# A change to a kernel

A Trainium2 kernel in raw Bass. Each change is traced through the code before it is run; then its result is given, and at the end why.

## The inputs

From the reference program:

~~~python
kernel_name = 'mk_perceiver_d2_seqx_r2_d7f2dc'
~~~

The reference program's inputs, by name, type and shape:

~~~text
x: float32 [1, 512, 512]
ctx_1024: float32 [1, 8192, 512]
mask_S2_ik0: int32 [8192]
L0_xattn_qkv_w: float32 [1536, 512]
L0_xattn_proj_w: float32 [512, 512]
L0_xattn_proj_b: float32 [512]
L0_attn_sin: float32 [2048, 32]
L0_attn_cos: float32 [2048, 32]
L0_attn_decay: float32 [16, 2, 1]
L0_attn_Wq: float32 [512, 512]
L0_attn_Wv: float32 [512, 512]
L0_attn_Wo: float32 [512, 512]
L0_attn_Wg: float32 [512, 512]
L0_attn_ln_g: float32 [512]
L0_attn_ln_b: float32 [512]
L0_ffn_w_gate: float32 [1536, 512]
L0_ffn_w_up: float32 [1536, 512]
L0_ffn_w_down: float32 [512, 1536]
L1_xattn_Wq: float32 [512, 512]
L1_xattn_Wkv: float32 [64, 512]
L1_xattn_Wc: float32 [512, 512]
L1_attn_W_in: float32 [2320, 512]
L1_attn_conv_w: float32 [1280, 4]
L1_attn_conv_b: float32 [1280]
L1_attn_dt_bias: float32 [16]
L1_attn_A_log: float32 [16]
L1_attn_D: float32 [16]
L1_attn_norm_w: float32 [1024]
L1_attn_W_out: float32 [512, 1024]
L1_ffn_w1: float32 [2048, 512]
L1_ffn_conv_w: float32 [2048, 1, 3]
L1_ffn_conv_b: float32 [2048]
L1_ffn_w2: float32 [512, 2048]
~~~

## The kernel

This version passes the check below. Parts that the changes do not touch are left out, as marked.

~~~python
from contextlib import ExitStack
import concourse.bass as bass
from concourse import mybir
F32 = mybir.dt.float32
F16 = mybir.dt.float16
BF16 = mybir.dt.bfloat16
I32 = mybir.dt.int32
U32 = mybir.dt.uint32
ALU = mybir.AluOpType
ACT = mybir.ActivationFunctionType
AX = mybir.AxisListType
RMAX = bass.bass_isa.ReduceOp.max
RADD = bass.bass_isa.ReduceOp.add
P = 128
D = 512
DT = D // P
N = 512
NT = N // P
M = 8192
MT = M // P
CH = 4
NCH = MT // CH
PAIRS = NCH // 2
EPS = 1e-5
ROUND = 12582912.0
FF0 = 1536
F0T = FF0 // P
QB = 32
ATT_H = 16
DH = D // ATT_H
SSM_H = 16
SSM_P = 64
SSM_I = SSM_H * SSM_P
SSM_N = 128
CONV = SSM_I + 2 * SSM_N
CVT = CONV // P
IT = SSM_I // P
PROJ = 2 * SSM_I + 2 * SSM_N + SSM_H
FF1 = 2048
F1T = FF1 // P
NEG = -1e30
Q_SCALE = float(D // 8) ** -0.5
def layout(v, np):
    def arr(name):
        return np.asarray(v[name])
    def blocks32(w):
        o, i = w.shape
        return w.reshape(o // QB, QB, i // P, P // QB, QB).transpose(3, 1, 2, 0, 4).reshape(P, (i // P) * o)
    def columns(x):
        return x.reshape(-1, P).T
# ... lines 51 to 54 left out
    out = {
# ... lines 56 to 68 left out
        "Wk1T": np.tile(wkv[:DH].T, (1, P // DH)), "Wv1T": wkv[DH:].T,
# ... lines 70 to 80 left out
def perceiver_kernel(nc, a, out):
    ctx = ExitStack()
    with ctx:
        def sb(name, shape, dt):
            return ctx.enter_context(nc.sbuf_tensor(name, shape, dt))
        def sem(name):
            return ctx.enter_context(nc.semaphore(name))
        X = sb("X", [P, NT, D], F32)
        XN = sb("XN", [P, NT, D], F32)
        XT = sb("XT", [P, DT, N], F32)
        IDENT = sb("IDENT", [P, P], F32)
        ONES = sb("ONES", [P, P], F32)
        MEANW = sb("MEANW", [P, P], F32)
        UPPER = sb("UPPER", [P, P], F32)
        IDENTB = sb("IDENTB", [P, P], BF16)
        FUTUREB = sb("FUTUREB", [P, P], BF16)
        ZROW = sb("ZROW", [1, D], F16)
        MASKI = sb("MASKI", [P, MT], I32)
        MASK = sb("MASK", [P, MT], F32)
        W_RECIP = sb("W_RECIP", [P, 8], F32)
        W_MEAN = sb("W_MEAN", [P, 2], F32)
        MASKC = sb("MASKC", [P, 2, CH], F32)
        EPSC = sb("EPSC", [P, 1], F32)
        STATS = sb("STATS", [P, NT, 6], F32)
        MV = sb("MV", [P, NT, 2], F32)
        STD = sb("STD", [P, NT], F32)
        RSTD = sb("RSTD", [P, NT], F32)
        COLS = sb("COLS", [P, 64], F32)
        SM = sb("SM", [P, 64], F32)
        arena = sb("arena", [P, 178 * 256], F32)
        PS = ctx.enter_context(nc.psum_tensor("PS", [P, 8, 512], F32))
        def view(at, shape, dt=F32):
            size = 2 if dt in (F16, BF16) else 4
            n = 1
            for s in shape:
                n *= s
            v = arena[:, at // 4:(at + n * size) // 4]
            if dt != F32:
                v = v.bitcast(dt)
            if len(shape) == 1:
                return v
            if len(shape) == 2:
                return v.rearrange("p (a b) -> p a b", a=shape[0])
            return v.rearrange("p (a b c) -> p a b c", a=shape[0], b=shape[1])
        K = 1024
        def marks(*names):
            return {name: n + 1 for n, name in enumerate(names)}
        PE_MARK = marks("s0_close", "s0_den", "s1_mean", "s1_var", "s4_dt_psum", "s5_row_psum", "s5_col_psum")
        DVE_MARK = marks("s0_mask", "s1_rstd", "w_scale", "s3_memidx", "s4_dtb", "s4_dta", "s5_xinv", "s5_row", "s5_amb2")
        ACT_MARK = marks("s1_std", "s4_softplus", "s4_rms")
        POOL_MARK = marks("s0_primed", "const_ready", "s1_wall", "s3_primed", "s3_iota", "s4_pad", "s5_pad", "s5_amb")
        pe_marks = sem("pe_marks")
        dve_marks = sem("dve_marks")
        act_marks = sem("act_marks")
        pool_marks = sem("pool_marks")
        w_in = {i: sem(f"w_in{i}") for i in (0, 1, 3, 4, 5)}
        raw_in = [sem(f"raw_in{i}") for i in range(4)]
        small_in = sem("small_in")
        x_in = sem("x_in")
        mask_in = sem("mask_in")
        bias_in = sem("bias_in")
        x_done = sem("x_done")
        out_psum = sem("out_psum")
        ln_stats = sem("ln_stats")
        ln_var = sem("ln_var")
        ln_std = sem("ln_std")
        ln_rstd = sem("ln_rstd")
        ln_xn = sem("ln_xn")
        xt_psum = sem("xt_psum")
        xt_ready = sem("xt_ready")
        dve_order = sem("dve_order")
        settled = sem("settled")
        act_order = sem("act_order")
        pool_order = sem("pool_order")
        def settle(eng):
            eng.sem_inc(settled, 1)
        def layernorm_dve(dve, stage, link, finish=True):
            if stage:
                dve.wait_ge(x_done, NT * stage)
            for t in range(NT):
                dve.bn_stats(STATS[:, t, :], X[:, t, :]).then_inc(ln_stats, 1)
            dve.wait_ge(ln_stats, NT * (stage + 1))
            for t in range(NT):
                dve.bn_aggr(MV[:, t, :], STATS[:, t, :]).then_inc(ln_var, 1)
            dve.wait_ge(ln_std, stage + 1)
            dve.reciprocal(RSTD[:, :], STD[:, :]).then_inc(ln_rstd, 1)
            dve.wait_ge(ln_rstd, stage + 1)
            for t in range(NT):
                ins = dve.tensor_scalar(XN[:, t, :], X[:, t, :], MV[:, t, 0:1], RSTD[:, t:t + 1],
                                        ALU.subtract, ALU.mult)
                if finish:
                    ins.then_inc(ln_xn, 1)
                else:
                    ins.then_inc(dve_order, 1)
                    link.add(1)
        def layernorm_act(act, stage):
            act.wait_ge(ln_var, NT * (stage + 1))
            act.activation(STD[:, :], MV[:, :, 1], ACT.Sqrt, bias=EPSC[:, 0:1]).then_inc(ln_std, 1)
        def transpose_x_pe(pe, stage):
            pe.wait_ge(ln_xn, NT * (stage + 1))
            for c in range(DT):
                for t in range(NT):
                    ins = pe.transpose(PS[:, c, t * P:(t + 1) * P], XN[:, t, c * P:(c + 1) * P], IDENT[:, :])
                ins.then_inc(xt_psum, 1)
        def transpose_x_act(act, stage):
            for c in range(DT):
                act.wait_ge(xt_psum, DT * stage + c + 1)
                act.copy(XT[:, c, :], PS[:, c, :]).then_inc(xt_ready, 1)
        class Order:
            def __init__(self, eng, s):
                self.eng, self.s, self.n = eng, s, 0
            def add(self, n):
                self.n += n
            def __call__(self, ins):
                self.n += 1
                ins.then_inc(self.s, 1)
                self.eng.wait_ge(self.s, self.n)
            def note(self, ins):
                self.n += 1
                ins.then_inc(self.s, 1)
            def wait(self):
                self.eng.wait_ge(self.s, self.n)
        ST = view(0, [MT, N])
        CR = view(128 * K, [2, CH, 512])
        CHI = view(144 * K, [2, CH, 512], F16)
        CLO = view(152 * K, [2, CH, 512], F16)
        QHI = view(160 * K, [DT, N], F16)
        QLO = view(164 * K, [DT, N], F16)
        PHI = view(160 * K, [CH, N], F16)
        PLO = view(172 * K, [CH, N], F16)
        PSUMS = view(164 * K, [N])
        RUNMAX = view(168 * K, [N])
        COLMAX = view(170 * K, [N])
        WQ = view(0, [DT, D])
        WK = view(8 * K, [DT, D])
        WQK = view(16 * K, [DT, D])
        WVT = XN
        PROJT = XT
        O = view(0, [NT, D])
        Z = view(8 * K, [DT, D])
        BIAS = view(16 * K, [D])
        s0_wqk_psum = sem("s0_wqk_psum")
        s0_wqk = sem("s0_wqk")
        s0_q_psum = sem("s0_q_psum")
        s0_q_hi = sem("s0_q_hi")
        s0_q_lo = sem("s0_q_lo")
        s0_chunk = [sem("s0_chunk0"), sem("s0_chunk1")]
        s0_hi = sem("s0_hi")
        s0_lo = sem("s0_lo")
        s0_scores = sem("s0_scores")
        s0_max = sem("s0_max")
        s0_copied = sem("s0_copied")
        s0_colmax = sem("s0_colmax")
        s0_row = [sem("s0_row0"), sem("s0_row1")]
        s0_shift = sem("s0_shift")
        s0_exp = sem("s0_exp")
        s0_p_hi = sem("s0_p_hi")
        s0_p_lo = sem("s0_p_lo")
        s0_sum = sem("s0_sum")
        s0_c_hi = sem("s0_c_hi")
        s0_c_lo = sem("s0_c_lo")
        s0_pv = sem("s0_pv")
        s0_maskc = sem("s0_maskc")
        s0_o = sem("s0_o")
        s0_z_psum = sem("s0_z_psum")
        s0_z = sem("s0_z")
        ctxT = a["ctxT"]
        ctx_rows = a["ctx"].rearrange("(k j p) c -> k p j c", j=CH, p=P)
        BANKS = 8
        AHEAD_SPLIT = 2
        AHEAD_TILES = CH + 1
        AHEAD_BANK = BANKS
        def s0_sp(sp):
            sp.dma_start(WQ, a["wq0"].rearrange("(t p) c -> p t c", p=P)).then_inc(w_in[0], 16)
            sp.dma_start(WK, a["wk0"].rearrange("(t p) c -> p t c", p=P)).then_inc(w_in[0], 16)
            sp.dma_start(MASKI[:, :], a["mask"]).then_inc(mask_in, 16)
            sp.wait_ge(pool_marks, POOL_MARK["s0_primed"])
            with sp.Fori(0, PAIRS) as i:
                for b in range(2):
                    sp.wait_ge(s0_hi, i * 2 + b + 1)
                    sp.wait_ge(s0_lo, i * 2 + b + 1)
                    sp.dma_start(CR[:, b], a["ctxT"][i * 2 + b]).then_inc(s0_chunk[b], 16)
            sp.dma_start(WVT[:, :, :], a["wvT0"].rearrange("(t p) c -> p t c", p=P)).then_inc(w_in[0], 16)
            sp.dma_start(PROJT[:, :, :], a["projT0"].rearrange("(t p) c -> p t c", p=P)).then_inc(w_in[0], 16)
            sp.wait_ge(s0_hi, NCH + AHEAD_SPLIT)
            sp.wait_ge(s0_lo, NCH + AHEAD_SPLIT)
            with sp.Fori(0, PAIRS) as i:
                for b in range(2):
                    sp.wait_ge(s0_c_hi, (i * 2 + b) * CH + 1)
                    sp.wait_ge(s0_c_lo, (i * 2 + b) * CH + 1)
                    sp.dma_start(CR[:, b], ctx_rows[i * 2 + b]).then_inc(s0_row[b], 16)
            sp.wait_ge(pe_marks, PE_MARK["s0_close"])
            sp.dma_start(BIAS, a["projb0"].partition_broadcast(P)).then_inc(bias_in, 16)
            s1_loads(sp)
            s2_loads(sp)
        def setup_pool(pool, link):
            link(pool.memset(IDENT[:, :], 0.0))
            link(pool.affine_select(out=IDENT[:, :], in_=IDENT[:, :], compare_op=ALU.not_equal, fill=1.0,
                                    base=0, pattern=[[-1, P]], channel_multiplier=1))
            link(pool.memset(ONES[:, :], 1.0))
            link(pool.affine_select(out=UPPER[:, :], in_=ONES[:, :], compare_op=ALU.is_ge, fill=0.0,
                                    base=0, pattern=[[1, P]], channel_multiplier=-1))
            link(pool.tensor_copy(IDENTB[:, :], IDENT[:, :]))
            link(pool.memset(FUTUREB[:, :], 0.0))
            link(pool.affine_select(out=FUTUREB[:, :], in_=FUTUREB[:, :], compare_op=ALU.is_ge, fill=NEG,
                                    base=0, pattern=[[1, P]], channel_multiplier=-1))
            link(pool.memset(MEANW[:, :], 1.0 / D))
            link(pool.memset(EPSC[:, :], EPS))
            link(pool.memset(ZROW[:, :], 0.0))
            pool.sem_inc(s0_hi, AHEAD_SPLIT)
            pool.sem_inc(s0_lo, AHEAD_SPLIT)
            for s in (s0_scores, s0_c_hi, s0_c_lo, s0_pv):
                pool.sem_inc(s, AHEAD_TILES)
            pool.sem_inc(s0_copied, AHEAD_BANK)
            pool.sem_inc(pool_marks, 1)
            pool.sem_inc(pool_marks, 1)
        def s0_pool(pool, link):
            with pool.Fori(0, PAIRS) as i:
                for b in range(2):
                    c = i * 2 + b
                    pool.wait_ge(s0_chunk[b], i * 16 + 16)
                    pool.wait_ge(s0_scores, c * CH + 1)
                    pool.tensor_scalar(CHI[:, b], CR[:, b], 1.0, 0.0, ALU.mult, ALU.add).then_inc(s0_hi, 1)
                    pool.wait_ge(s0_hi, c + 1 + AHEAD_SPLIT)
                    pool.tensor_tensor(CLO[:, b], CR[:, b], CHI[:, b], ALU.subtract).then_inc(s0_lo, 1)
            pool.wait_ge(s0_max, MT + 1)
            link(pool.partition_all_reduce(COLMAX, RUNMAX, P, RMAX))
            pool.wait_ge(s0_copied, MT + AHEAD_BANK)
            pool.wait_ge(dve_marks, DVE_MARK["s0_mask"])
            with pool.Fori(0, PAIRS) as i:
                for b in range(2):
                    c = i * 2 + b
                    for j in range(CH):
                        pool.tensor_tensor(ST[:, c * CH + j, :], ST[:, c * CH + j, :], COLMAX,
                                           ALU.subtract).then_inc(s0_shift, 1)
                        if j == 0:
                            pool.wait_ge(s0_row[b], i * 16 + 16)
                            pool.wait_ge(s0_maskc, c + 1)
                            pool.wait_ge(s0_pv, c * CH + 1)
                        pool.tensor_scalar(CHI[:, b, j, :], CR[:, b, j, :], MASKC[:, b, j:j + 1], 0.0,
                                           ALU.mult, ALU.add).then_inc(s0_c_hi, 1)
        def s0_act(act, link):
            layernorm_act(act, 0)
            for c in range(DT):
                act.wait_ge(s0_wqk_psum, c + 1)
                act.copy(WQK[:, c, :], PS[:, 4 + c, :]).then_inc(s0_wqk, 1)
            transpose_x_act(act, 0)
            for c in range(DT):
                act.wait_ge(s0_q_psum, c + 1)
                act.activation(QHI[:, c, :], PS[:, c, :], ACT.Copy, scale=Q_SCALE).then_inc(s0_q_hi, 1)
            with act.Fori(0, PAIRS) as i:
                for b in range(2):
                    for j in range(CH):
                        k = (i * 2 + b) * CH + j
                        act.wait_ge(s0_scores, k + 1 + AHEAD_TILES)
                        act.activation(ST[:, k, :], PS[:, b * CH + j, :], ACT.Copy).then_inc(s0_copied, 1)
            with act.Fori(0, PAIRS) as i:
                for b in range(2):
                    c = i * 2 + b
                    for j in range(CH):
                        k = c * CH + j
                        act.wait_ge(s0_shift, k + 1)
                        act.activation(ST[:, k, :], ST[:, k, :], ACT.Exp).then_inc(s0_exp, 1)
                        act.wait_ge(s0_exp, k + 1)
                        act.wait_ge(s0_pv, k + 2)
                        settle(act)
                        act.copy(PHI[:, j, :], ST[:, k, :]).then_inc(s0_p_hi, 1)
            for c in range(DT):
                act.wait_ge(s0_z_psum, c + 1)
                act.copy(Z[:, c, :], PS[:, 4 + c, :]).then_inc(s0_z, 1)
                if c:
                    add_round(act, c - 1)
        def s0_dve(dve, link):
            layernorm_dve(dve, 0, link)
            dve.wait_ge(mask_in, 16)
            dve.tensor_scalar(MASK[:, :], MASKI[:, :], 0.0, None, ALU.not_equal).then_inc(dve_marks, 1)
            for c in range(DT):
                dve.wait_ge(s0_q_hi, c + 1)
                dve.scalar_tensor_tensor(out=QLO[:, c, :], in0=PS[:, c, :], scalar=Q_SCALE, in1=QHI[:, c, :],
                                         op0=ALU.mult, op1=ALU.subtract).then_inc(s0_q_lo, 1)
            dve.memset(RUNMAX, -3.0e38).then_inc(s0_max, 1)
            with dve.Fori(0, PAIRS) as i:
                for b in range(2):
                    for j in range(CH):
                        k = (i * 2 + b) * CH + j
                        dve.wait_ge(s0_copied, k + 1 + AHEAD_BANK)
                        dve.wait_ge(s0_max, k + 1)
                        dve.tensor_tensor(RUNMAX, ST[:, k, :], RUNMAX, ALU.max).then_inc(s0_max, 1)
            dve.wait_ge(dve_marks, DVE_MARK["s0_mask"])
            dve.memset(PSUMS, 0.0).then_inc(s0_sum, 1)
            with dve.Fori(0, PAIRS) as i:
                for b in range(2):
                    c = i * 2 + b
                    dve.wait_ge(s0_c_lo, c * CH + 1)
                    dve.tensor_copy(MASKC[:, b, :], MASK[:, bass.ds(c * CH, CH)]).then_inc(s0_maskc, 1)
                    dve.wait_ge(s0_maskc, c + 1)
                    dve.wait_ge(s0_pv, c * CH + 1)
                    for j in range(CH):
                        k = c * CH + j
                        dve.wait_ge(s0_c_hi, k + 1 + AHEAD_TILES)
                        dve.scalar_tensor_tensor(out=CLO[:, b, j, :], in0=CR[:, b, j, :],
                                                 scalar=MASKC[:, b, j:j + 1], in1=CHI[:, b, j, :],
                                                 op0=ALU.mult, op1=ALU.subtract).then_inc(s0_c_lo, 1)
                        dve.wait_ge(s0_p_hi, k + 1)
                        dve.wait_ge(s0_pv, k + 2)
                        dve.tensor_tensor(PLO[:, j, :], ST[:, k, :], PHI[:, j, :],
                                          ALU.subtract).then_inc(s0_p_lo, 1)
                        dve.wait_ge(s0_sum, k + 1)
                        dve.tensor_tensor(PSUMS, PSUMS, ST[:, k, :], ALU.add).then_inc(s0_sum, 1)
            dve.wait_ge(pe_marks, PE_MARK["s0_den"])
            link(dve.reciprocal(COLS[:, 0:NT], PS[:, 4, 0:NT]))
            for t in range(NT):
                dve.tensor_scalar(O[:, t, :], PS[:, t, :], COLS[:, t:t + 1], None, ALU.mult).then_inc(s0_o, 1)
            for p in range(4):
                requantise(dve, link, p)
            dve.wait_ge(bias_in, 16)
            for t in range(NT):
                link(dve.tensor_tensor(X[:, t, :], X[:, t, :], BIAS, ALU.add))
            for t in range(NT):
                dve.wait_ge(out_psum, t + 1)
                dve.tensor_tensor(X[:, t, :], PS[:, t, :], X[:, t, :], ALU.add).then_inc(x_done, 1)
        def s0_pe(pe):
            pe.wait_ge(w_in[0], 32)
            for c in range(DT):
                for d in range(DT):
                    ins = pe.matmul(PS[:, 4 + c, :], WQ[:, d, c * P:(c + 1) * P], WK[:, d, :],
                                    start=(d == 0), stop=(d == DT - 1))
                ins.then_inc(s0_wqk_psum, 1)
            transpose_x_pe(pe, 0)
            pe.wait_ge(xt_ready, DT)
            pe.wait_ge(s0_wqk, DT)
            for e in range(DT):
                for c in range(DT):
                    ins = pe.matmul(PS[:, e, :], WQK[:, c, e * P:(e + 1) * P], XT[:, c, :],
                                    start=(c == 0), stop=(c == DT - 1))
                ins.then_inc(s0_q_psum, 1)
            pe.wait_ge(s0_q_hi, DT)
            pe.wait_ge(s0_q_lo, DT)
            with pe.Fori(0, PAIRS) as i:
                for b in range(2):
                    c = i * 2 + b
                    pe.wait_ge(s0_hi, c + 1 + AHEAD_SPLIT)
                    pe.wait_ge(s0_lo, c + 1 + AHEAD_SPLIT)
                    for j in range(CH):
                        k = c * CH + j
                        pe.wait_ge(s0_copied, k + 1)
                        bank = PS[:, b * CH + j, :]
                        cols = slice(j * P, (j + 1) * P)
                        for e in range(DT):
                            pe.matmul(bank, CHI[:, b, e, cols], QHI[:, e, :], start=(e == 0), stop=False)
                            pe.matmul(bank, CHI[:, b, e, cols], QLO[:, e, :], start=False, stop=False)
                            ins = pe.matmul(bank, CLO[:, b, e, cols], QHI[:, e, :], start=False,
                                            stop=(e == DT - 1))
                        ins.then_inc(s0_scores, 1)
            pe.wait_ge(s0_copied, MT + AHEAD_BANK)
            for t in range(NT):
                pe.matmul(PS[:, t, :], ZROW[:, 0:P], ZROW[:, :], start=True, stop=False)
            with pe.Fori(0, PAIRS) as i:
                for b in range(2):
                    for j in range(CH):
                        k = (i * 2 + b) * CH + j
                        pe.wait_ge(s0_c_hi, k + 1 + AHEAD_TILES)
                        pe.wait_ge(s0_c_lo, k + 1 + AHEAD_TILES)
                        pe.wait_ge(s0_p_hi, k + 1)
                        pe.wait_ge(s0_p_lo, k + 1)
                        for t in range(NT):
                            cols = slice(t * P, (t + 1) * P)
                            pe.matmul(PS[:, t, :], PHI[:, j, cols], CHI[:, b, j, :], start=False, stop=False)
                            pe.matmul(PS[:, t, :], PHI[:, j, cols], CLO[:, b, j, :], start=False, stop=False)
                            ins = pe.matmul(PS[:, t, :], PLO[:, j, cols], CHI[:, b, j, :], start=False, stop=False)
                        ins.then_inc(s0_pv, 1)
            for t in range(NT):
                ins = pe.matmul(PS[:, t, :], ZROW[:, 0:P], ZROW[:, :], start=False, stop=True)
            ins.then_inc(pe_marks, 1)
            pe.wait_ge(s0_sum, MT + 1)
            for t in range(NT):
                ins = pe.matmul(PS[:, 4, t:t + 1], PSUMS[:, t * P:(t + 1) * P], ONES[:, 0:1], start=True, stop=True)
            ins.then_inc(pe_marks, 1)
            pe.wait_ge(w_in[0], 64)
            pe.wait_ge(s0_o, NT)
            for c in range(DT):
                for t in range(NT):
                    ins = pe.matmul(PS[:, 4 + c, :], O[:, t, c * P:(c + 1) * P], PROJT[:, t, :],
                                    start=(t == 0), stop=(t == NT - 1))
                ins.then_inc(s0_z_psum, 1)
            pe.wait_ge(s0_z, DT)
            for t in range(NT):
                for c in range(DT):
                    ins = pe.matmul(PS[:, t, :], WVT[:, c, t * P:(t + 1) * P], Z[:, c, :],
                                    start=(c == 0), stop=(c == DT - 1))
                ins.then_inc(out_psum, 1)
        RW = view(18 * K, [4, DT, D])
        STATE = view(50 * K, [DT, N])
        SQ = STATE
        Y = view(58 * K, [DT, N])
        GATE = view(66 * K, [DT, N])
        RSTDB = view(74 * K, [N])
        WABS = view(0, [2, 2048])
        LAM, LNG, LNB = SM[:, 0:DT], SM[:, DT:2 * DT], SM[:, 2 * DT:3 * DT]
        s1_proj = sem("s1_proj")
        s1_state = sem("s1_state")
        s1_y = sem("s1_y")
        s1_gate = sem("s1_gate")
        s1_cent = sem("s1_cent")
        s1_sq = sem("s1_sq")
        s1_mod = sem("s1_mod")
        s1_abs = sem("s1_abs")
        def s1_loads(sp):
            for n, name in enumerate(("WvT", "WqT", "WgT", "WoT")):
                sp.dma_start(RW[:, n], a[name].rearrange("(t p) c -> p t c", p=P)).then_inc(w_in[1], 16)
            for dst, name in ((LAM, "lam"), (LNG, "lng"), (LNB, "lnb")):
                sp.dma_start(dst, a[name]).then_inc(w_in[1], 16)
        def s1_pool(pool, link):
            scale_pieces(pool, 0, 10)
            pool.wait_ge(s1_abs, 8)
            pool.partition_all_reduce(COLS[:, 56:64], COLS[:, 48:56], P, RADD).then_inc(pool_marks, 1)
        def s1_act(act, link):
            act.wait_ge(x_done, NT * 1)
            for r in range(2):
                act.dma_start(WABS[:, r, :], a["w12"][r]).then_inc(raw_in[r], 16)
            layernorm_act(act, 1)
            transpose_x_act(act, 1)
            for e in range(DT):
                for r in (2 * e, 2 * e + 1):
                    act.wait_ge(raw_in[r % 2], 16 * (r // 2 + 1))
                    act.activation(WABS[:, r % 2, :], WABS[:, r % 2, :], ACT.Abs,
                                   accum_out=COLS[:, 48 + r:49 + r]).then_inc(s1_abs, 1)
                add_round(act, 3 + e)
                if e < DT - 1:
                    for r in (2 * e + 2, 2 * e + 3):
                        act.wait_ge(s1_abs, r - 1)
                        act.dma_start(WABS[:, r % 2, :], a["w12"][r]).then_inc(raw_in[r % 2], 16)
                act.wait_ge(s1_proj, 3 * e + 3)
                act.activation(GATE[:, e, :], PS[:, (3 * e + 2) % 8, :], ACT.Silu).then_inc(s1_gate, 1)
            add_round(act, 7)
            for e in range(DT):
                act.wait_ge(s1_cent, e + 1)
                act.activation(SQ[:, e, :], Y[:, e, :], ACT.Square).then_inc(s1_sq, 1)
            act.wait_ge(pe_marks, PE_MARK["s1_var"])
            act.activation(RSTDB, PS[:, 5, :], ACT.Sqrt, bias=EPSC[:, 0:1]).then_inc(act_marks, 1)
# ... lines 521 to 583 left out
        UP = view(0, [F0T, N])
        GT = view(24 * K, [F0T, N])
        SG = view(48 * K, [F0T, N])
        PIECE = FF0
        PIECES = 3 * F0T * D // PIECE
        FRAW = view(76 * K, [4, PIECE])
        NBLK = PIECE // QB
        BSC = view(100 * K, [PIECES, NBLK])
        BRC = view(102 * K + 512, [PIECES, NBLK])
        FW = view(106 * K, [3, F0T * D])
        FWP = view(106 * K, [PIECES, PIECE])
        UPW = FW[:, 0].rearrange("p (t o) -> p t o", t=DT)
        GTW = FW[:, 1].rearrange("p (t o) -> p t o", t=DT)
        DNW = FW[:, 2].rearrange("p (t o) -> p t o", t=F0T)
        TILE_MAG = view(105 * K, [2, F0T])
        SLICES = 3
        PER = F0T // SLICES
        AM = COLS[:, 8:13]
        AR = COLS[:, 16:21]
        SC = COLS[:, 24:29]
        RC = COLS[:, 32:37]
# ... lines 605 to 625 left out
        def s2_loads(sp):
            for p in range(PIECES):
                if p >= 4:
                    sp.wait_ge(s2_w, p - 3)
                sp.dma_start(FRAW[:, p % 4, :], a["ffnB"][p]).then_inc(s2_raw[p % 4], 16)
# ... lines 631 to 645 left out
        def scale_pieces(pool, start, end):
            for p in range(start, end):
                w = FRAW[:, p % 4, :].rearrange("p (k s) -> p k s", s=QB)
                pool.wait_ge(s2_brc, p + 1)
                pool.tensor_tensor(w, w, BRC[:, p, :].unsqueeze(2).to_broadcast([P, NBLK, QB]),
                                   ALU.mult).then_inc(s2_scaled, 1)
        def add_round(act, p):
            act.wait_ge(s2_scaled, p + 1)
            act.activation(FRAW[:, p % 4, :], FRAW[:, p % 4, :], ACT.Copy, bias=ROUND).then_inc(s2_rounded, 1)
        def tiles(v, k):
            return v[:, k * PER:(k + 1) * PER, :]
# ... lines 657 to 693 left out
            def scale_of(n, last=None):
                dve.wait_ge(s2_all, n + 1)
                if last is not None:
                    link(dve.tensor_scalar(AR[:, n:n + 1], AR[:, n:n + 1], SC[:, last:last + 1], None, ALU.mult))
                link(dve.tensor_scalar(SC[:, n:n + 1], AR[:, n:n + 1], 1.0 / 32767.0, 1e-12, ALU.mult, ALU.max))
                if last is None:
                    dve.reciprocal(RC[:, n:n + 1], SC[:, n:n + 1]).then_inc(s2_scale, 1)
                else:
                    link(dve.reciprocal(RC[:, n:n + 1], SC[:, n:n + 1]))
                    dve.tensor_scalar(RC[:, n:n + 1], RC[:, n:n + 1], SC[:, last:last + 1], None,
                                      ALU.mult).then_inc(s2_scale, 1)
                dve.wait_ge(s2_scale, n + 1)
            def magnitude(n, v):
                dve.tensor_reduce(AM[:, n:n + 1], v, AX.XY, ALU.max, apply_absolute_value=True).then_inc(s2_mag, 1)
# ... lines 708 to 714 left out
            def tile_magnitudes(g):
                dve.wait_ge(s2_gt, g + 1)
                dve.tensor_reduce(TILE_MAG[:, 0, g:g + 1], GT[:, g, :], AX.X, ALU.max,
                                  apply_absolute_value=True).then_inc(s2_tmag, 1)
                dve.wait_ge(s2_up, g + 1)
                dve.tensor_reduce(TILE_MAG[:, 1, g:g + 1], UP[:, g, :], AX.X, ALU.max,
                                  apply_absolute_value=True).then_inc(s2_tmag, 1)
# ... lines 722 to 796 left out
        QS = view(146 * K, [DT, N])
        TRAW = view(154 * K, [2048])
        TMID = view(162 * K, [2048])
        TOP8 = view(170 * K, [2, NT, 8])
        IDX8 = view(171 * K, [2, NT, 8], U32)
        TOPV = view(172 * K, [NCH, NT])
        TOPI = view(172 * K + 512, [NCH, NT])
        FROM_END = view(173 * K, [NCH, NT], I32)
        FROM_ENDF = view(173 * K + 512, [NCH, NT])
        BEST = view(174 * K, [NT])
        MEMIDX = view(174 * K + 64, [NT], U32)
        NMAX = view(174 * K + 512, [NT * ATT_H])
        RS3 = view(175 * K, [NT * ATT_H])
        MEM = view(106 * K, [NT, D])
        MEMT = view(114 * K, [DT, N])
        MKT = view(122 * K, [N])
        MVAL = view(124 * K, [NT, DH])
        PB = view(126 * K, [6, N])
        ATTT = view(138 * K, [DT, N])
        PTB = view(154 * K, [2, NT, N])
        UNITS = NT * ATT_H
        LAG = 4
# ... lines 819 to 863 left out
        def s3_pool(pool, link):
# ... lines 865 to 871 left out
            with pool.Fori(0, PAIRS) as i:
                for b in range(2):
                    c = i * 2 + b
                    pool.wait_ge(s3_chunk[b], i * 16 + 16)
                    pool.wait_ge(s3_scores, c * CH + 1)
                    settle(pool)
                    pool.tensor_scalar(CHI3[:, b], CR3[:, b], 1.0, 0.0, ALU.mult, ALU.add).then_inc(s3_hi, 1)
                    pool.wait_ge(s3_hi, c + 1 + AHEAD_SPLIT)
# ... lines 880 to 902 left out
            def turn(u):
                h, t = u // NT, u % NT
                act.wait_ge(s3_pt_psum, u + 1)
                if h >= 2:
                    act.wait_ge(s3_pv, h - 1)
                act.copy(PTB[:, h % 2, :, t * P:(t + 1) * P],
                         PS[:, 4 + u % 2, :].rearrange("p (m l) -> p m l", m=NT)).then_inc(s3_pt[1], 1)
# ... lines 910 to 924 left out
        def s3_dve(dve, link):
# ... lines 926 to 929 left out
            with dve.Fori(0, PAIRS) as i:
                for b in range(2):
                    c = i * 2 + b
                    for t in range(NT):
                        dve.wait_ge(s3_scores, c * CH + t + 1 + AHEAD_TILES)
                        settle(dve)
                        dve.max(TOP8[:, b, t, :], PS[:, b * CH + t, :]).then_inc(s3_max, 1)
                    for t in range(NT):
                        dve.wait_ge(s3_max, c * CH + t + 1)
                        settle(dve)
                        dve.max_index(IDX8[:, b, t, :], TOP8[:, b, t, :], PS[:, b * CH + t, :]).then_inc(s3_idx, 1)
                    dve.tensor_copy(TOPV[:, c, :], TOP8[:, b, :, 0])
# ... lines 942 to 960 left out
            def turn(u):
                h, t = u // NT, u % NT
                dve.wait_ge(s3_pt_psum, u + 1)
                if h >= 2:
                    dve.wait_ge(s3_pv, h - 1)
                dve.tensor_copy(PTB[:, h % 2, :, t * P:(t + 1) * P],
                                PS[:, 4 + u % 2, :].rearrange("p (m l) -> p m l", m=NT)).then_inc(s3_pt[0], 1)
# ... lines 968 to 1022 left out
            def logits(u):
                h, t = u // NT, u % NT
                rows = slice(DH * (h % 4), DH * (h % 4) + DH)
                if u >= 4:
                    pe.wait_ge(s3_p, u - 3)
                pe.matmul(PS[:, u % 4, :], QS[rows, h // 4, t * P:(t + 1) * P], MKT[rows, :],
                          start=True, stop=True).then_inc(s3_logits, 1)
            def turn(u):
                pe.wait_ge(s3_pn, u + 1)
                if u >= 2:
                    pe.wait_ge(s3_pt[u % 2], u // 2)
                for m in range(NT):
                    ins = pe.transpose(PS[:, 4 + u % 2, m * P:(m + 1) * P], PB[:, u % 6, m * P:(m + 1) * P],
                                       IDENT[:, :])
                ins.then_inc(s3_pt_psum, 1)
            def weigh(h):
                pe.wait_ge(s3_pt[0], 2 * h + 2)
                pe.wait_ge(s3_pt[1], 2 * h + 2)
                if h >= 8:
                    pe.wait_ge(s3_attt, h // 4 - 1)
                for m in range(NT):
                    ins = pe.matmul(PS[DH * (h % 4):DH * (h % 4) + DH, 6 + (h // 4) % 2, :], MVAL[:, m, :],
                                    PTB[:, h % 2, m, :], start=(m == 0), stop=(m == NT - 1))
                ins.then_inc(s3_pv, 1)
# ... lines 1047 to 1059 left out
        WIN = view(0, [DT, PROJ])
        WOUT = view(37 * K, [IT, D])
        XBC = view(85 * K, [CVT, N + 3])
        CV = view(106 * K, [CVT, N])
        ZG = view(127 * K, [NT, SSM_I])
        YS = view(143 * K, [NT, SSM_I])
        DTX = view(85 * K, [SSM_I])
        WDTX = view(89 * K, [SSM_I])
        DECAY = view(93 * K, [SSM_H, P])
        BNAT = view(163 * K, [P])
        HS = view(101 * K, [SSM_I])
        TMP = view(159 * K, [SSM_I])
        YT = view(106 * K, [IT, N])
        SMALL = 164 * K
        CONVW = view(SMALL, [CVT, 4])
        CONVB = view(SMALL + 256, [CVT])
        DTB = view(SMALL + 512, [SSM_H])
        ALOG = view(SMALL + 768, [SSM_H])
        SSMD = view(SMALL + 1024, [SSM_H])
        NORMW = view(SMALL + 1280, [IT])
        DTV = view(SMALL + 1536, [NT, SSM_H])
        DTA = view(SMALL + 1792, [NT, SSM_H])
        DTE = view(SMALL + 2048, [NT, SSM_H])
        LA = view(SMALL + 2304, [3, SSM_H])
        ELA = view(SMALL + 2560, [3, SSM_H])
        NLA = view(SMALL + 2816, [SSM_H])
        MS = view(SMALL + 3072, [NT])
        RMS = view(SMALL + 3328, [NT])
# ... lines 1088 to 1111 left out
        def heads(v, n=SSM_H):
            return v.rearrange("p (h c) -> p h c", h=n)
        def s4_loads(sp):
            sp.dma_start(WIN, a["WinT"].rearrange("(t p) c -> p t c", p=P)).then_inc(w_in[4], 16)
            sp.dma_start(WOUT, a["WoutT"].rearrange("(t p) c -> p t c", p=P)).then_inc(w_in[4], 16)
        def s4_sp(sp):
            sp.wait_ge(x_done, NT * 4)
            for dst, name in ((CONVW, "convw"), (CONVB, "convb"), (NORMW, "normw")):
                sp.dma_start(dst, a[name]).then_inc(small_in, 16)
            for dst, name in ((DTB, "dtb"), (ALOG, "alog"), (SSMD, "ssmd")):
                sp.dma_start(dst, a[name].partition_broadcast(P)).then_inc(small_in, 16)
        def s4_pool(pool, link):
            pool.wait_ge(x_done, NT * 4)
            pool.memset(XBC[:, :, 0:3], 0.0).then_inc(pool_marks, 1)
# ... lines 1126 to 1309 left out
        XQT = view(85 * K, [DT, N], BF16)
        HT = view(89 * K, [F1T, N + 2])
        CO = view(122 * K, [F1T, N])
        HQ = view(154 * K, [F1T, N], BF16)
        ROWSC = view(170 * K, [N])
        AMX = view(172 * K, [N])
        AMB = view(174 * K, [N])
        HSC = view(176 * K, [N])
        FCW = view(0, [F1T, 3])
        FCB = view(1 * K, [F1T])
        HABS = view(2 * K, [2, N])
        XCL = COLS[:, 0:4]
        XSC = COLS[:, 4:8]
        XINV = COLS[:, 8:12]
        OSC = COLS[:, 20:24]
# ... lines 1325 to 1331 left out
        def s5_sp(sp):
            sp.wait_ge(x_done, NT * 5)
            sp.dma_start(FCW, a["fconvw"]).then_inc(w_in[5], 16)
            sp.dma_start(FCB, a["fconvb"]).then_inc(w_in[5], 16)
        def s5_pool(pool, link):
            pool.wait_ge(x_done, NT * 5)
            pool.memset(HT[:, :, 0:1], 0.0)
            pool.memset(HT[:, :, N + 1:N + 2], 0.0).then_inc(pool_marks, 1)
            pool.wait_ge(s5_mag, F1T + 1)
            pool.partition_all_reduce(AMB, AMX, P, RMAX).then_inc(pool_marks, 1)
        def s5_act(act, link):
            layernorm_act(act, 5)
            for c in range(DT):
                act.wait_ge(xt_psum, DT * 5 + c + 1)
                act.copy(XQT[:, c, :], PS[:, c, :]).then_inc(xt_ready, 1)
            for g in range(F1T):
                act.wait_ge(s5_conv, g + 1)
                act.activation(CO[:, g, :], CO[:, g, :], ACT.Silu).then_inc(s5_silu, 1)
                act.wait_ge(s5_silu, g + 1)
                if g >= 2:
                    act.wait_ge(s5_mag, g)
                act.activation(HABS[:, g % 2, :], CO[:, g, :], ACT.Abs).then_inc(s5_habs, 1)
# ... lines 1354 to 1370 left out
            def magnitude(g):
                dve.wait_ge(s5_habs, g + 1)
                dve.wait_ge(s5_mag, g + 1)
                dve.tensor_tensor(AMX, HABS[:, g % 2, :], AMX, ALU.max).then_inc(s5_mag, 1)
# ... lines 1375 to 1430 left out
        def _(sp):
            sp.dma_start(X[:, :, :], a["x"].rearrange("(t p) c -> p t c", p=P)).then_inc(x_in, 16)
            for part in (s0_sp, s3_sp, s4_sp, s5_sp):
                part(sp)
            sp.wait_ge(x_done, NT * 6)
            sp.dma_start(out.rearrange("(t p) c -> p t c", p=P), X[:, :, :]).then_inc(out_done, 16)
            sp.wait_ge(out_done, 16)
        @block.gpsimd
        def _(pool):
            link = Order(pool, pool_order)
            setup_pool(pool, link)
            for part in (s0_pool, s1_pool, s2_pool, s3_pool, s4_pool, s5_pool):
                part(pool, link)
        @block.scalar
        def _(act):
            link = Order(act, act_order)
            act.wait_ge(pool_marks, POOL_MARK["const_ready"])
            for part in (s0_act, s1_act, s2_act, s3_act, s4_act, s5_act):
                part(act, link)
        @block.vector
        def _(dve):
            link = Order(dve, dve_order)
            dve.wait_ge(x_in, 16)
            dve.wait_ge(pool_marks, POOL_MARK["const_ready"])
            for part in (s0_dve, s1_dve, s2_dve, s3_dve, s4_dve, s5_dve):
                part(dve, link)
        @block.tensor
        def _(pe):
            pe.wait_ge(pool_marks, POOL_MARK["const_ready"])
            for part in (s0_pe, s1_pe, s2_pe, s3_pe, s4_pe, s5_pe):
                part(pe)
def kernel(**inputs):
# ... lines 1463 to 1468 left out
    for name, value in layout(inputs, np).items():
        value = np.ascontiguousarray(value)
        arrays[f"in_{name}"] = value
        aps[name] = nc.dram_tensor(f"in_{name}", value.shape, mb.dt.from_np(value.dtype), kind="ExternalInput").ap()
    out = nc.dram_tensor("out_latents", (N, D), F32, kind="ExternalOutput").ap()
# ... lines 1474 to 1477 left out
~~~

## The check

Each version is built for the chip and then run in the instruction-level simulator with its race detector on. The run must end, and the outputs must be finite and agree with the reference within bounds. A version can fail by a data race, a semaphore race, a deadlock, NaN or inf, wrong values, a read of memory that it has not written, or a refusal by the build. The simulator fills memory that was never written with NaN and refuses most reads of bytes that still belong to an earlier tile. The race detector takes semaphore waits and drains, with what follows from them, as order. Queue order serves between TensorE's matmuls and transposes, except in the row-tile case below; on another engine it does not order a compute instruction's write after an earlier compute instruction's read, whatever the distance. It also counts as data races, when nothing orders them, two engines on one PSUM bank and 32-partition quadrant, reads included; two matmuls from different row tiles of one tiling mode into one bank and quadrant; and two Pool instructions in which different Q7 cores both read or both write the same 16 partitions, the cores being counted from each operand's start partition. A wait on an engine's compute instruction covers its earlier compute instructions. Most reads of SBUF or PSUM bytes last written under another tensor's name are refused, padding included.

## Change 1, to the kernel above

~~~diff
--- before.py
+++ after.py
@@ -300,6 +300,7 @@
                     c = i * 2 + b
                     pool.wait_ge(s0_chunk[b], i * 16 + 16)
                     pool.wait_ge(s0_scores, c * CH + 1)
+                    settle(pool)
                     pool.tensor_scalar(CHI[:, b], CR[:, b], 1.0, 0.0, ALU.mult, ALU.add).then_inc(s0_hi, 1)
                     pool.wait_ge(s0_hi, c + 1 + AHEAD_SPLIT)
                     pool.tensor_tensor(CLO[:, b], CR[:, b], CHI[:, b], ALU.subtract).then_inc(s0_lo, 1)
@@ -317,7 +318,8 @@
                             pool.wait_ge(s0_row[b], i * 16 + 16)
                             pool.wait_ge(s0_maskc, c + 1)
                             pool.wait_ge(s0_pv, c * CH + 1)
-                        pool.tensor_scalar(CHI[:, b, j, :], CR[:, b, j, :], MASKC[:, b, j:j + 1], 0.0,
+                        settle(pool)
+                    pool.tensor_scalar(CHI[:, b, j, :], CR[:, b, j, :], MASKC[:, b, j:j + 1], 0.0,
                                            ALU.mult, ALU.add).then_inc(s0_c_hi, 1)
         def s0_act(act, link):
             layernorm_act(act, 0)
~~~

### Trace

1. The diff in order.
 - Hunk 1, `s0_pool` first loop: adds `settle(pool)`, one increment of `settled`, before the write of `CHI[:, b]`.
 - Hunk 2, `s0_pool` second loop: adds `settle(pool)` inside `for j`, after the `if j == 0` body. It also moves the `tensor_scalar` that writes `CHI[:, b, j, :]` and increments `s0_c_hi` left by one level, from the `for j` body to the `for b` body. It touches CHI, CR, MASKC, `s0_c_hi` and `settled`.

2. Hunk 1. `settle` is `eng.sem_inc(settled, 1)`. Could the increment satisfy some wait? No printed wait names `settled`, and `s3_pool` has the same call in the same place. The added increment comes after `pool.wait_ge(s0_scores, c * CH + 1)`. The `tensor_scalar` keeps its own `s0_hi` increment, and the next line waits `c + 1 + AHEAD_SPLIT`. For c=0 that is 3 (primed 2 plus 1); for c=15 it is 18. Nothing here changes an order, so this hunk closes.

3. Hunk 2, what the moved line does. After `for j in range(CH)` has unrolled, Python leaves j=3. Per chunk, Pool now issues four shifts of `ST[:, c * CH + j, :]`, four settles and one write of `CHI[:, b, 3, :]` with `MASKC[:, b, 3:4]`. The operands are in SBUF and are legal shapes for Pool. `s0_c_hi` rises by 1 per chunk, not by 4. Its prime is `AHEAD_TILES` = CH + 1 = 5, so it is 6 after c=0, 7 after c=1, and at most 5 + 16 = 21 after c=15. The old total was 5 + 64 = 69.

4. The readers of that count. PE waits `s0_c_hi >= k + 1 + AHEAD_TILES`: 6 at k=0, 7 at k=1, 38 at k=32, 69 at k=63. DVE waits the same numbers before each CLO write. SP waits `(i * 2 + b) * CH + 1`: 1 and 5 on the first trip, both met by the prime, then 9 for c=2. The last tile's 69 exceeds the possible 21, so PE and DVE cannot finish even if Pool never blocked.

5. Where does it stop first? Chunk 0 by hand.
 - Pool: shift k=0; `s0_row[0] >= 16` is met by SP's first load; `s0_maskc >= 1` is met by DVE's first `tensor_copy`; `s0_pv >= 1` is primed. Shifts 1 to 3 follow, then the CHI write, and `s0_c_hi` = 6.
 - DVE at k=0: `s0_c_hi >= 6` is met, CLO tile 0 is written, then `s0_p_hi >= 1` is met by ACT, PLO is written, and PSUMS is updated.
 - PE at k=0: 6 is met, `s0_c_lo >= 6` is met, and `s0_pv` goes from 5 to 6.
 - DVE at k=1: waits for `s0_c_hi >= 7`.

6. Can Pool supply the 7? Its chunk 1 issues the shift of k=4, making `s0_shift` 5, then meets `s0_row[1] >= 16` because SP passed 5. It then waits `s0_maskc >= c + 1` = 2. The only increment of `s0_maskc` to 2 is DVE's `tensor_copy` of chunk 1, which follows all four j trips of chunk 0 in DVE's stream. DVE is held at k=1 for `s0_c_hi >= 7`, which only Pool's chunk 1 write gives. That is a closed cycle between Pool and DVE. PE is held at k=1 too. ACT goes on as far as k=4, where `s0_pv >= 6` is met, and then stops at k=5 for `s0_shift >= 6`. SP stops at 9.

7. Does a race come before this? ACT's rewrite of `PHI[:, 0, :]` at k=4 waits `s0_pv >= 6`, which follows PE's k=0 reads, and PE had waited on DVE's `s0_p_lo`. Pool's write of `CHI[:, 0, 3, :]` follows its wait `s0_copied >= MT + AHEAD_BANK`, so all score matmuls are behind it. DVE reads `CHI[:, 0, 0, :]`, last written in the first loop by Pool and covered by the later Pool increment to 6. No unordered pair appears.

8. Tile 0 is also multiplied with stale CHI contents: finite, initialised bytes under the same name. That could make the values less exact, since DVE forms CLO from the same CHI, but no output is stored before the stop. `s0_c_hi` is incremented by Pool alone, first by the priming `sem_inc` and then by one compute instruction's increments in order, so no semaphore race arises from it.

9. Weighing. The cycle of step 6 holds on every schedule and comes at the second tile of the weighted pass. The stale CHI tiles of step 8 rank behind it, since the run never reaches the output store. The forecast is a deadlock, with DVE waiting for `s0_c_hi` 7 and Pool for `s0_maskc` 2.

Verdict before the run: it deadlocks (chance of passing: 1 in 100).

### Result

The version deadlocked.

~~~text
DeadlockException: Deadlock detected!
simulate(): machine quiescent with 6 timeline(s) still parked — deadlock:
  Core 0: DVE waits for PL, PL waits for DVE.
  The program has branches, so an instruction said to be still to come may never run.
  Core 0: DVE is stuck at I-1895 (TensorScalarPtr, kernel.py:383): s0_c_hi (Sem150) is 6 and must be >= 7. PL I-343 (TensorScalarPtr, kernel.py:322) adds 1 on each pass of its loop, and PL is stuck in that loop at I-358; 1 more instruction would add to it.
  Core 0: PL is stuck at I-358 (RegisterAlu, just before kernel.py:315): s0_maskc (Sem153) is 1 and must be >= 2. DVE I-1866 (TensorCopy, kernel.py:377) adds 1 on each pass of its loop, and DVE is stuck in that loop at I-1895; 1 more instruction would add to it.
  Core 0: SP is stuck at I-100 (EventSemaphore, just before kernel.py:271): s0_c_hi (Sem150) is 6 and must be >= 9. PL I-343 (TensorScalarPtr, kernel.py:322) adds 1 on each pass of its loop, and PL is stuck in that loop at I-358; 1 more instruction would add to it.
  Core 0: ACT is stuck at I-5865 (FusedRegOps, just before kernel.py:345): s0_shift (Sem145) is 5 and must be >= 6. PL I-292 (TensorTensor, kernel.py:315) adds 1 on each pass of its loop, and PL is stuck in that loop at I-358; 7 more instructions would add to it.
  Core 0: PE is stuck at I-3786 (EventSemaphore, just before kernel.py:450): s0_c_hi (Sem150) is 6 and must be >= 7. PL I-343 (TensorScalarPtr, kernel.py:322) adds 1 on each pass of its loop, and PL is stuck in that loop at I-358; 1 more instruction would add to it.
~~~

## Trying a fix

Steps 3 and 6 found this: DVE is held at `s0_c_hi` 6 of 7, PL at `s0_maskc` 1 of 2. The moved `tensor_scalar` set it off. The repair must supply one masked CHI write and increment per tile; returning that line to `for j` does, with both settles kept.

~~~diff
--- before.py
+++ after.py
@@ -320,5 +320,5 @@
                             pool.wait_ge(s0_pv, c * CH + 1)
                         settle(pool)
-                    pool.tensor_scalar(CHI[:, b, j, :], CR[:, b, j, :], MASKC[:, b, j:j + 1], 0.0,
+                        pool.tensor_scalar(CHI[:, b, j, :], CR[:, b, j, :], MASKC[:, b, j:j + 1], 0.0,
                                            ALU.mult, ALU.add).then_inc(s0_c_hi, 1)
         def s0_act(act, link):
~~~

Each of the four tiles of a chunk is written and counted again, so `s0_c_hi` reaches 5 + 64 = 69, the last value that PE and DVE wait for. The remaining difference from the passing kernel is 16 + 64 = 80 more increments of `settled`, which no printed wait names. A left-out wait on `settled`, or a limit on its total, is a small risk, since ACT and the later Pool loop already increment it. A pass is expected. Chance of passing: 95 in 100.

The patched version passed the check.

The pass confirms that one masked CHI write and increment per tile frees the waits in the simulator; the patched version was not run on a chip. The patch cures the fault and adds no wait. It gives up the part of the change that moved the write out of `for j`, and keeps both settles, neither of which was tested alone. No printed place shows the same slip.

## Why change 1 failed

The deciding rule comes from the code: a semaphore wait needs as many increments as it counts. Before the change, the `tensor_scalar` stood in `for j`, so each tile supplied its own count.

The Trainium skill's page on debugging hangs names unsatisfiable semaphore waits as a cause of hangs, so a chip would hang too (not run).

The trace in hindsight. Steps 3, 4 and 6 decide the case and hold. The result settles step 7's doubt only this far: no race was reported before the stop, and the patched version ran to its end without one. The second fault of step 8, tiles 0 to 2 of each chunk left with old CHI contents, is absent from the patched version, which writes every tile. No run shows its values. Step 2 rests on printed waits only, since parts of the kernel are left out; the patched version keeps that `settle(pool)` and passed.

To carry over. When an edit changes how often an instruction that carries an increment is issued, by its indentation or otherwise, count its increments per trip and in total, with the priming value, against every wait. A wait above the total that can be reached never passes, with or without a cycle. To find where the run stops first, check whether the starved waiter itself supplies what the incrementing engine needs next.
